# A change to a kernel

A Trainium2 kernel in raw Bass. Each change is traced through the code before it is run; then its result is given, and at the end why.

## The inputs

From the reference program:

~~~python
kernel_name = 'mk_adaln_ffn_d2_seqx_r8_7a10b1'
~~~

The reference program's inputs, by name, type and shape:

~~~text
x: float32 [128, 32, 128]
cond_8: float32 [128, 8]
L0_cond_W_base: float32 [128, 128]
L0_cond_b_base: float32 [128]
L0_cond_As: float32 [8, 16, 128]
L0_cond_Bs: float32 [8, 128, 16]
L0_ffn_weight: float32 [128, 128]
L0_ffn_gamma: float32 [128]
L0_ffn_beta: float32 [128]
L1_cond_skill_gate: float32 [8, 128, 512]
L1_cond_skill_up: float32 [8, 128, 512]
L1_cond_skill_down: float32 [8, 512, 128]
L1_cond_shared_gate: float32 [128, 512]
L1_cond_shared_up: float32 [128, 512]
L1_cond_shared_down: float32 [512, 128]
L1_ffn_w_gate: float32 [384, 128]
L1_ffn_w_up: float32 [384, 128]
L1_ffn_w_down: float32 [128, 384]
~~~

## The kernel

This version passes the check below. Parts that the changes do not touch are left out, as marked.

~~~python
from contextlib import ExitStack
import concourse.bass as bass
from concourse import mybir
F32 = mybir.dt.float32
F32R = mybir.dt.float32r
BF16 = mybir.dt.bfloat16
I32 = mybir.dt.int32
I16 = mybir.dt.int16
U16 = mybir.dt.uint16
U32 = mybir.dt.uint32
ALU = mybir.AluOpType
ACT = mybir.ActivationFunctionType
X = mybir.AxisListType.X
ADD, SUB, MUL = ALU.add, ALU.subtract, ALU.mult
T = 32
E = 8
SL = 8
NT = 39
NSLOT = SL * NT
XR = 4
RM = 12582912.0
J0 = 2
EARLY = J0 + 3
class Queue:
    def __init__(self, sem):
        self.sem, self.n, self.items = sem, 0, []
    def do(self, fn, *waits, sig=True):
        self.n += bool(sig)
        self.items.append((waits, fn, self.sem if sig else None, 1))
        return (self.sem, self.n)
    def dma(self, fn, sem, count, *waits):
        self.items.append((waits, fn, sem, 16))
        return (sem, 16 * count)
    def wait(self, *waits):
        self.items.append((waits, None, None, 0))
    def emit(self, eng):
        seen = {}
        for waits, fn, sem, by in self.items:
            for s, v in waits:
                if v > seen.get(s.name, 0):
                    eng.wait_ge(s, v)
                    seen[s.name] = v
            if fn is not None:
                ins = fn(eng)
                if sem is not None:
                    ins.then_inc(sem, by)
def program(nc, x, cond, Wb, bb, As, Bs, fw, gamma, beta, sg, su, sd, hg, hu, hd, wg, wu, wd, out):
    ctx = ExitStack()
    with ctx:
        base = 16512
        off = [base]
        def at(name, shape, dt, o=None):
            n = 2 if dt in (BF16, I16, U16) else 4
            for d in shape[1:]:
                n *= d
            n = (n + 31) // 32 * 32
            if o is None:
                o = off[0]
                off[0] += n
            assert o + n <= 229344, (name, o + n)
            return nc.alloc_sbuf_tensor_at(name, shape, dt, offset=o)
        def sem(name):
            return ctx.enter_context(nc.semaphore(name))
        ps = ctx.enter_context(nc.psum_tensor("ps", [128, 4096], F32))
        bank = [ps[:, 512 * i:512 * i + 512] for i in range(8)]
        X1 = at("X1", [128, T, 128], F32)
        identF = at("identF", [128, 128], F32)
        WQ = at("WQ", [128, 9, 128], F32)
        S = at("S", [128, 192], F32)
        S4 = at("S4", [128, 48], F32)
# ... lines 71 to 74 left out
        WD = at("WD", [128, 2, E * 512], F32R)
        Wr = at("Wr", [128, 3, 2, 2, 512], F32R)
        RX = off[0]
        XT = at("XT", [128, 2, T, 128], F32R)
        C = at("C", [128, T, 128], F32)
        RH = off[0]
# ... lines 81 to 84 left out
        RQ = off[0]
# ... lines 86 to 91 left out
        SD = at("SD", [128, 2, 512], F32R)
# ... lines 93 to 97 left out
        xTh = at("xTh", [128, 3, 512], F32R)
        xTl = at("xTl", [128, 3, 512], F32R)
        hs = at("hs", [128, 2, 512], F32)
        sq = at("sq", [128, 2, 512], F32)
        stg = at("stg", [128, 8, 512], F32)
        wbr = at("wbr", [128, 128], F32)
        asr = at("asr", [128, 128], F32)
        bsr = at("bsr", [128, 128], F32)
# ... lines 106 to 110 left out
        ones = at("ones", [128, 128], F32)
        tri = at("tri", [128, 128], F32)
        ctr = at("ctr", [128, 128], F32)
# ... lines 114 to 120 left out
        ST = at("ST", [128, 2, 8], F32)
        KC = at("KC", [128, 8], F32)
# ... lines 123 to 125 left out
        WbTh = at("WbTh", [128, 128], F32R)
        WbTl = at("WbTl", [128, 128], F32R)
        AsTh = at("AsTh", [128, 128], F32R)
        AsTl = at("AsTl", [128, 128], F32R)
        BT = at("BT", [128, 128], F32)
        w2T = at("w2T", [128, 128], F32)
        grow = at("grow", [1, 3, 128], F32)
        assert off[0] <= RQ
        wdr = at("wdr", [128, E, 512], F32, R1 + 32768)
        xnT = at("xnT", [128, T * 128], F32, RQ)
        qT = at("qT", [128, T * 128], BF16, RQ + 16384)
        X1w = X1[:, :, :].rearrange("p t c -> p (t c)")
# ... lines 138 to 141 left out
        U = at("U", [128, 3, 4096], F32, R1 + 49152)
        G = at("G", [128, 3, 4096], F32, RH)
# ... lines 144 to 148 left out
        wscr = nc.dram_tensor("wscr", (E * 128, 2048), F32, kind="Internal").ap()
        yscr = nc.dram_tensor("yscr", (SL * NT, 4096), F32, kind="Internal").ap()
        pe, act, dve, pool, sp = (Queue(sem(n)) for n in ("s_pe", "s_act", "s_dve", "s_pool", "s_sp"))
        def tr(o_, i_, id_):
            return lambda e: e.transpose(o_, i_, id_)
        def mm(o_, l, r, start, stop):
            return lambda e: e.matmul(o_, l, r, start=start, stop=stop, skip_group_check=True)
        def cp(o_, i_):
            return lambda e: e.tensor_copy(o_, i_)
        def acp(o_, i_, func=ACT.Copy, **kw):
            return lambda e: e.activation(o_, i_, func, **kw)
        def tt(o_, a, b, op):
            return lambda e: e.tensor_tensor(o_, a, b, op)
        def ts(o_, a, s1, s2, op0, op1=ALU.bypass):
            return lambda e: e.tensor_scalar(o_, a, s1, s2, op0, op1)
        def stt(o_, a, s, b, op0, op1):
            return lambda e: e.scalar_tensor_tensor(out=o_, in0=a, scalar=s, in1=b, op0=op0, op1=op1)
        def red(o_, i_, op, absv=False):
            return lambda e: e.tensor_reduce(o_, i_, X, op, apply_absolute_value=absv)
        def split(src, hi, lo, *waits, free=()):
            a = act.do(acp(hi, src), *waits, *free)
            return a, dve.do(tt(lo, src, hi.bitcast(F32), SUB), a, *waits, *free)
        s_in = [sem(f"s_in{i}") for i in range(8)]
        s_wst = [sem(f"s_wst{i}") for i in range(4)]
        s_stg = [sem(f"s_stg{i}") for i in range(8)]
        s_wd = [sem(f"s_wd{i}") for i in range(E)]
        l_x, l_stg, stg_free = [], {}, {}
        NG = 2 * E
        NR = NG + 3
        def load_w(n):
            b = n % 8
            if n < NG:
                src, dst, turned = (sg, su)[n % 2][n // 2], stg[:, b, :], False
            elif n < NR:
                src, dst, turned = (hg, hu, hd)[n - NG], stg[:, b, :], n == NR - 1
            else:
                src, dst, turned = sd[n - NR], wdr[:, n - NR, :], True
            if turned:
                src, dst = src.rearrange("(c p) h -> p c h", p=128), dst.rearrange("p (c h) -> p c h", c=4)
            if n < NR:
                l_stg[n] = sp.dma(lambda e: e.dma_start(dst, src), s_stg[b], n // 8 + 1, *opt(stg_free, n - 8))
            else:
                l_stg[n] = sp.dma(lambda e: e.dma_start(dst, src), s_wd[n - NR], 1)
        def opt(d, k):
            return (d[k],) if k in d else ()
        d_rm = dve.do(lambda e: e.memset(S4[:, 36:37], RM))
        d_one = dve.do(lambda e: e.memset(S4[0:1, 40:41], 1.0))
        RMC = S4[:, 36:37]
        l_cond = act.dma(lambda e: e.dma_start(S[:, 0:8], cond), s_in[0], 1)
        l_a0 = act.dma(lambda e: e.dma_start(asr[:, :], As.rearrange("e r c -> (e r) c")), s_in[1], 1)
        l_bs = act.dma(lambda e: e.dma_start(bsr[:, :].rearrange("o (e r) -> o e r", e=E), Bs.rearrange("e o r -> o e r")), s_in[4], 1)
        l_wb = act.dma(lambda e: e.dma_start(wbr[:, :], Wb), s_in[6], 1)
        act.do(acp(S[0:1, 15:16], S4[0:1, 40:41], ACT.Exp), d_one)
        for a_, b_ in ((0, 4), (4, 8), (8, 16), (16, 24), (24, 32)):
            k = sem(f"s_x{a_}")
            l = sp.dma(lambda e, a_=a_, b_=b_: e.dma_start(X1[:, a_:b_, :], x[:, a_:b_, :]), k, 1)
            l_x += [l] * ((b_ - a_) // 4)
        for k, v in enumerate((gamma, beta, bb)):
            l_gb = sp.dma(lambda e, k=k, v=v: e.dma_start(grow[0:1, k, :], v.rearrange("(a n) -> a n", a=1)), s_in[5], k + 1)
        load_w(0)
        load_w(1)
        l_fw = sp.dma(lambda e: e.dma_start(fwr[:, :], fw), s_in[2], 1)
        for n in range(2, 8):
            load_w(n)
        pool.do(lambda e: e.memset(identF[:, :], 0.0))
        pool.do(lambda e: e.memset(ones[:, :], 1.0))
        k_io8 = pool.do(lambda e: e.iota(ioi[:, :], pattern=[[1, NSLOT]], base=0, channel_multiplier=0))
        k_bc = pool.do(lambda e: e.iota(bcI[:, :], pattern=[[0, 1]], base=0, channel_multiplier=1))
        k0 = pool.do(lambda e: e.memset(tri[:, :], 1.0))
        k_id = pool.do(lambda e: e.affine_select(out=identF[:, :], in_=identF[:, :], compare_op=ALU.not_equal, fill=1.0,
                                                 base=0, pattern=[[-1, 128]], channel_multiplier=1), k0)
        k_tri = pool.do(lambda e: e.affine_select(out=tri[:, :], in_=tri[:, :], compare_op=ALU.is_gt, fill=0.0,
                                                  base=0, pattern=[[1, 128]], channel_multiplier=-1), k0)
        k_ctr = pool.do(ts(ctr[:, :], identF[:, :], 1.0, -1.0 / 128, MUL, ADD), k_id)
        k_kc = pool.do(lambda e: e.memset(KC[:, 0:4], -0.5))
        k_kd = pool.do(lambda e: e.memset(KC[:, 4:5], 1.0 / 128))
        nw, nd = 0, NR
        w_out = {}
        def split_w(count):
            nonlocal nw, nd
            for n in range(nw, min(nw + count, NR)):
                b = n % 8
                if n < NG:
                    hi, lo, free = wst[:, n % 4, 0, :], wst[:, n % 4, 1, :], opt(w_out, n - 4)
                else:
                    m = n - NG
                    hi, lo, free = (SHh[m][:, :], SHl[m][:, :], ()) if m < 2 else (SD[:, 0, :], SD[:, 1, :], ())
                a = act.do(acp(hi, stg[:, b, :]), l_stg[n], *free)
                stg_free[n] = pool.do(tt(lo, stg[:, b, :], hi.bitcast(F32), SUB), a)
                if n < NG:
                    w_out[n] = sp.dma(lambda e, n=n: e.dma_start(
                        wscr[128 * (n // 2):128 * (n // 2) + 128, 1024 * (n % 2):1024 * (n % 2) + 1024],
                        wst[:, n % 4, :, :].bitcast(F32).rearrange("p a h -> p (a h)")), s_wst[n % 4], n // 4 + 1, stg_free[n])
                if n + 8 < NR:
                    load_w(n + 8)
                elif nd < NR + E:
                    load_w(nd)
                    nd += 1
                nw = n + 1
        def split_d(e_):
            ws = slice(512 * e_, 512 * e_ + 512)
            hi, lo = WD[:, 0, ws], WD[:, 1, ws]
            a = act.do(acp(hi, wdr[:, e_, :]), l_stg[NR + e_])
            return pool.do(tt(lo, wdr[:, e_, :], hi.bitcast(F32), SUB), a)
        tok = {}
        def route():
            b = dve.do(lambda e: e.tensor_reduce(S[:, 12:13], S[:, 0:8], X, ALU.max, negate=True), l_cond)
            c_e = act.do(acp(S[:, 16:24], S[:, 0:8], ACT.Exp, bias=S[:, 12:13], scale=1.0, accum_out=S[:, 13:14]), b)
            a = dve.do(ts(w2r[:, :].rearrange("b (e r) -> b e r", e=E),
                          S[:, 0:8].rearrange("b (e a) -> b e a", a=1).broadcast_to([128, E, 16]), 2.0, None, MUL), l_cond)
            p_ = pe.do(tr(bank[6][:, 384:512], w2r[:, :], identF[:, :]), a, k_id)
            tok["w2"] = dve.do(cp(w2T[:, :], bank[6][:, 384:512]), p_)
            d_ = dve.do(lambda e: e.reciprocal(S[:, 14:15], S[:, 13:14]), c_e)
            d_ = dve.do(ts(S[:, 16:24], S[:, 16:24], S[:, 14:15], None, MUL), d_)
            a = dve.do(cp(iof[:, :], ioi[:, :]), k_io8)
            d_ = dve.do(lambda e: e.max(S[:, 24:32], S[:, 16:24]), d_)
            yield
            d_i = dve.do(lambda e: e.max_index(sidx[:, :], S[:, 24:32], S[:, 16:24]), d_)
            d_ = dve.do(tt(S[:, 32:33], S[:, 24:25], S[:, 25:26], ADD), d_)
            dve.do(cp(S[:, 40:42], sidx[:, 0:2]), d_i)
            d_ = dve.do(lambda e: e.reciprocal(S[:, 33:34], S[:, 32:33]), d_)
            d2 = (dve.sem, dve.n - 1)
# ... lines 271 to 274 left out
            d4 = dve.do(tt(S[:, 64:72], S[:, 48:56], S[:, 56:64], ADD), d3)
            tok["w01"] = dve.do(stt(S[:, 38:40], S[:, 34:36], 1.0 / 12, S[:, 36:38], MUL, ADD), d_)
            yield True
            pe.do(mm(bank[6][:, 0:8], tri[:, :], S[:, 64:72], True, True), d4, k_tri, sig=False)
            p_ = pe.do(mm(bank[6][:, 8:16], ones[:, :], S[:, 64:72], True, True))
            yield True
            dve.do(cp(S[:, 72:80], bank[6][:, 0:8]), p_)
            d_ = dve.do(ts(S[:, 80:88], bank[6][:, 8:16], 1.0 / SL, 0.5 - 0.5 / SL, MUL, ADD), p_)
            yield
            d_f = dve.do(red(S[:, 10:11], fwr[:, :], ADD, True), l_fw)
            d_ = dve.do(ts(S[:, 80:88], S[:, 80:88], RM, RM, ADD, SUB), d_)
            yield
            d_ = dve.do(cp(S[:, 88:96], S[:, 80:88]), d_)
            yield
            for i in range(1, E):
                d_ = dve.do(tt(S[:, 88 + i:89 + i], S[:, 87 + i:88 + i], S[:, 88 + i:89 + i], ADD), d_)
                yield
            d_ = dve.do(tt(S[:, 96:104], S[:, 88:96], S[:, 80:88], SUB), d_)
            d5 = dve.do(ts(etF[:, 0:NT], iof[0:1, 0:NT], S[0:1, 88:89], None, ALU.is_ge))
            yield
            d_ = dve.do(stt(S[:, 96:104], S[:, 96:104], float(SL), S[:, 72:80], MUL, ADD), d_)
            yield True
            p_f = pe.do(mm(bank[6][:, 16:17], ones[:, :], S[:, 10:11], True, True), d_f)
            for i in range(1, E - 1):
                yield
                d5 = dve.do(stt(etF[:, 0:NT], iof[0:1, 0:NT], S[0:1, 88 + i:89 + i], etF[:, 0:NT], ALU.is_ge, ADD), d5)
                if i < 3:
# ... lines 302 to 306 left out
                if i == 4:
                    for p in range(4):
                        tok["sidx"] = dve.do(ts(sidx[:, 2 * p:2 * p + 2], S[:, 42:44], 4.0, float(p), MUL, ADD), d_)
            yield
            dve.do(ts(tmpP[:, :], iof[:, :], S[:, 42:43], None, ALU.is_equal), d_)
            dve.do(ts(etI[:, 0, 0:NT], etF[:, 0:NT], 512.0, None, MUL), d5)
            tok["et"] = dve.do(ts(etI[:, 1, 0:NT], etF[:, 0:NT], 128.0, None, MUL), d5)
            yield True
            dve.do(cp(bcF[:, :], bcI[:, :]), k_bc)
            d_P = dve.do(stt(Pm[:, :], iof[:, :], S[:, 43:44], tmpP[:, :], ALU.is_equal, ADD), (dve.sem, dve.n - 1))
            yield
            d_ = dve.do(ts(S[:, 44:45], bank[6][:, 16:17], 0.7 / 16384, None, MUL), p_f)
            yield
            d6 = dve.do(ts(S[:, 45:46], S[:, 44:45], -1.0, None, MUL), d_)
            dve.do(ts(tpos[:, :], fwr[:, :], S[:, 44:45], None, ALU.is_gt), d_)
            yield
            d_ = dve.do(ts(tneg[:, :], fwr[:, :], S[:, 45:46], None, ALU.is_lt), d6)
            yield True
            p_ = pe.do(mm(bank[6][0:1, 0:NSLOT], bcF[:, :], Pm[:, :], True, True), d_P)
            d7 = dve.do(tt(tsc[:, :], tpos[:, :], tneg[:, :], ADD), d_)
            d_ = dve.do(tt(tpos[:, :], tpos[:, :], tneg[:, :], SUB), d_)
            yield
            d7 = dve.do(red(S[:, 46:47], tsc[:, :], ADD), d7)
            yield
            d_ = dve.do(tt(tsc[:, :], tpos[:, :], fwr[:, :], MUL), d7)
            yield
            d_ = dve.do(red(S[:, 47:48], tsc[:, :], ADD), d_)
            yield True
            tok["ord"] = dve.do(cp(ordI[:, :], bank[6][0:1, 0:NSLOT]), p_)
            pe.do(mm(bank[6][:, 18:20], ones[:, :], S[:, 46:48], True, True), d_, tok["ord"], sig=False)
            p_ = pe.do(tr(bank[6][:, 384:512], tpos[:, :], identF[:, :]), tok["w2"])
            yield True
            d_ = dve.do(ts(S[:, 140:141], bank[6][:, 18:19], 1.0, None, ALU.max), p_)
            tok["tern"] = dve.do(cp(tern[:, :], bank[6][:, 384:512]), p_)
            yield
            d_ = dve.do(lambda e: e.reciprocal(S[:, 141:142], S[:, 140:141]), d_)
            yield
            tok["alpha"] = dve.do(tt(S[:, 142:143], S[:, 141:142], bank[6][:, 19:20], MUL), d_)
        routing = route()
        held = False
        def fill(k=1):
            nonlocal held
            for _ in range(k):
                if not held:
                    held = bool(next(routing, True))
        fill(1)
        A0, A1, AZ, AV, AR = (bank[0], bank[1]), bank[2], bank[3], bank[4], (bank[5], bank[7])
        a_xh, d_xl, d_hs, p_h, p_z, p_v, p_r = {}, {}, {}, {}, {}, {}, {}
        a_sq, a_zg, d_v, k_rs, d_xn, a_be, d_red = {}, {}, {}, {}, {}, {}, {}
        a_ws, d_ws = {}, {}
        def cols(j):
            return slice(512 * j, 512 * j + 512)
        SPLITS = (2, 2, 2, 2, 2, 2, 2, 2, 0, 3, 0, 0)
        for n in range(12):
            i, held = n, False
            if i < 8:
                for t in range(4):
                    p_ = pe.do(tr(A0[i % 2][:, 128 * t:128 * t + 128], X1[:, 4 * i + t, :], identF[:, :]),
                               l_x[i], k_id, *opt(d_xl, i - 2), sig=(t == 3))
                a_xh[i] = act.do(acp(xTh[:, i % 3, :], A0[i % 2]), p_, *opt(p_z, i - 3))
                d_xl[i] = dve.do(tt(xTl[:, i % 3, :], A0[i % 2], xTh[:, i % 3, :].bitcast(F32), SUB), a_xh[i], *opt(p_z, i - 3))
            if n == 0:
                p_ = pe.do(tr(bank[7][:, 128:256], asr[:, :], identF[:, :]), l_a0)
                a_ws[1] = act.do(acp(AsTh[:, :], bank[7][:, 128:256]), p_)
                d_ws[1] = dve.do(tt(AsTl[:, :], bank[7][:, 128:256], AsTh[:, :].bitcast(F32), SUB), a_ws[1])
            if n == 1:
                p_ = pe.do(mm(bank[5][:, 0:128], wbr[:, :], ctr[:, :], True, True), l_wb, k_ctr)
                a_ws[0] = act.do(acp(WbTh[:, :], bank[5][:, 0:128]), p_)
                d_ws[0] = dve.do(tt(WbTl[:, :], bank[5][:, 0:128], WbTh[:, :].bitcast(F32), SUB), a_ws[0])
                for k in range(3):
                    p_ = pe.do(mm(AZ[:, k:k + 1], grow[0:1, k, :], S4[0:1, 40:41], True, True), l_gb, d_one, sig=(k == 2))
                d_ = dve.do(cp(S[:, 8:10], AZ[:, 0:2]), p_)
                d_bb = dve.do(cp(S[:, 143:144], AZ[:, 2:3]), p_)
            i = n - 4
            if 0 <= i < 8:
                a_be[i] = act.do(acp(xnT[:, cols(i)], xnT[:, cols(i)], ACT.Identity, bias=S[:, 9:10]), d_xn[i])
            i = n - 2
            if 0 <= i < 8:
                b = i % 3
                pe.do(mm(AZ, WbTh[:, :], xTh[:, b, :], True, False), a_ws[0], a_bc, *opt(a_zg, i - 1), sig=False)
                pe.do(mm(AZ, WbTl[:, :], xTh[:, b, :], False, False), d_ws[0], sig=False)
                pe.do(mm(AZ, WbTh[:, :], xTl[:, b, :], False, False), sig=False)
                p_z[i] = pe.do(mm(AZ, BT[:, :], hs[:, i % 2, :], False, True), a_bt, d_hs[i])
                a_sq[i] = act.do(acp(sq[:, i % 2, :], AZ, ACT.Square, bias=KC[:, 5:6]), p_z[i], *opt(p_v, i - 2))
                a_zg[i] = act.do(acp(xnT[:, cols(i)], AZ, ACT.Identity, scale=S[:, 8:9], bias=KC[:, 6:7]), p_z[i], d_gb)
            fill(2)
            i = n - 1
            if 0 <= i < 8:
                b = i % 3
                pe.do(mm(A1, AsTh[:, :], xTh[:, b, :], True, False), a_xh[i], d_ws[1], *opt(d_hs, i - 1), sig=False)
                pe.do(mm(A1, AsTl[:, :], xTh[:, b, :], False, False), sig=False)
                p_h[i] = pe.do(mm(A1, AsTh[:, :], xTl[:, b, :], False, True), d_xl[i])
                d_hs[i] = dve.do(tt(hs[:, i % 2, :].rearrange("p (t b) -> p t b", t=4), A1.rearrange("p (t b) -> p t b", t=4),
                                    w2T[:, :].rearrange("p (a b) -> p a b", a=1).broadcast_to([128, 4, 128]), MUL),
                                 p_h[i], tok["w2"], *opt(p_z, i - 2))
            if n == 1:
                p_ = pe.do(mm(AV[:, 0:128], bsr[:, :], ctr[:, :], True, True), l_bs)
                a_bt = act.do(acp(BT[:, :], AV[:, 0:128]), p_)
                p_ = pe.do(mm(AZ[:, 8:9], ctr[:, :], S[:, 143:144], True, True), d_bb)
                a_bc = act.do(acp(KC[:, 5:6], AZ[:, 8:9]), p_)
                d_gb = dve.do(tt(KC[:, 6:7], KC[:, 5:6], S[:, 8:9], MUL), a_bc)
            i = n - 4
            if 0 <= i < 8:
                d_red[i] = dve.do(red(S[:, 184 + i:185 + i], xnT[:, cols(i)], ALU.max, True), a_be[i])
            fill(3)
            i = n - 2
            if 0 <= i < 8:
                for t in range(4):
                    p_v[i] = pe.do(mm(AV[:, t:t + 1], sq[:, i % 2, 128 * t:128 * t + 128], KC[:, 4:5], True, True),
                                   a_sq[i], k_kd, *opt(d_v, i - 1), sig=(t == 3))
                d_v[i] = dve.do(ts(ST[:, i % 2, 0:4], AV[:, 0:4], 1.0, 1e-5, MUL, ADD), p_v[i], *opt(k_rs, i - 2))
                k_rs[i] = pool.do(tt(ST[:, i % 2, 4:8], ST[:, i % 2, 0:4], KC[:, 0:4], ALU.pow), d_v[i], k_kc, *opt(p_r, i - 2))
            i = n - 3
            if 0 <= i < 8:
                B = AR[i % 2]
                for t in range(4):
                    p_r[i] = pe.do(mm(B[:, 128 * t:128 * t + 128], ST[:, i % 2, 4 + t:5 + t].broadcast_to([128, 128]),
                                      identF[:, :], True, True), k_rs[i], a_bc, d_gb, *opt(d_xn, i - 2), sig=(t == 3))
                d_xn[i] = dve.do(tt(xnT[:, cols(i)], B, xnT[:, cols(i)], MUL), p_r[i], a_zg[i])
            split_w(SPLITS[n])
            fill(4)
            if n == 4:
                sp.dma(lambda e: e.dma_start(WQ[:, 0:3, :], wu.rearrange("(k p) h -> p k h", p=128)), s_in[3], 1)
                sp.dma(lambda e: e.dma_start(WQ[:, 3:6, :], wg.rearrange("(k p) h -> p k h", p=128)), s_in[3], 2)
                l_r9 = sp.dma(lambda e: e.dma_start(WQ[:, 6:9, :], wd.rearrange("p (k i) -> p k i", k=3)), s_in[3], 3)
        for _ in routing:
            pass
        act.do(acp(S[:, 11:12], S[:, 13:14], ACT.Gelu_apprx_tanh))
        k_wm = (pool.sem, pool.n)
        a_wm = (act.sem, act.n)
        d_w01, d_sidx, d_ord, d_et = tok["w01"], tok["sidx"], tok["ord"], tok["et"]
        d_ = dve.do(red(S[:, 180:181], S[:, 184:192], ALU.max), *d_red.values())
        def turn_max(src, B, d_):
            return pe.do(tr(B[0:1, 0:128], src, identF[:, :]), d_)
        def top_max(B, k, p_):
            return dve.do(red(S4[0:1, 41 + k:42 + k], B[0:1, 0:128], ALU.max), p_)
        def spread_max(B, k, d_):
            return pe.do(mm(B[:, 128:129], S4[0:1, 40:41].broadcast_to([1, 128]), S4[0:1, 41 + k:42 + k], True, True), d_, d_one)
        def keep_warm(k, B, w_, x_, *waits):
            for _ in range(k):
                pe.do(mm(B, w_, x_, True, True), *waits, sig=False)
        def allmax(src, B, k, d_, *busy):
            def warm(i):
                if busy:
                    keep_warm(busy[0][i], *busy[1:])
            warm(0)
            p_ = turn_max(src, B, d_)
            warm(1)
            p_ = spread_max(B, k, top_max(B, k, p_))
            warm(2)
            return p_
        k_ = allmax(S[:, 180:181], bank[6], 0, d_, (12, 1, 7), bank[2], WbTh[:, :], xTh[:, 0, :])
        d_ = dve.do(ts(S[:, 182:183], bank[6][:, 128:129], 1e-8, 1.0 / 127, ALU.max, MUL), k_)
        dve.do(lambda e: e.reciprocal(S[:, 183:184], S[:, 182:183]), d_)
        d_sa = dve.do(tt(S[:, 180:181], S[:, 182:183], S[:, 142:143], MUL), d_)
# ... lines 462 to 464 left out
        def quant(j):
            c = slice(512 * j, 512 * j + 512)
            a_q[j] = act.do(acp(xnT[:, c], xnT[:, c], ACT.Identity, scale=S[:, 183:184], bias=RMC), d_sa, d_rm)
            d_qt[j] = dve.do(ts(qT[:, c], xnT[:, c], RM, None, SUB), a_q[j], *lastA)
        def product(j):
            c = slice(512 * j, 512 * j + 512)
            for t in range(4):
                p_ = pe.do(mm(bank[5 + j % 3][:, 128 * t:128 * t + 128], qT[:, c][:, 128 * t:128 * t + 128], tern[:, :],
                              True, True), d_qt[j], *opt(fP, j - 3), sig=(t == 3))
            p_q[j] = p_
        def add_x(j):
            xj = X1w[:, 512 * j:512 * j + 512]
            d_q[j] = dve.do(stt(xj, bank[5 + j % 3], S[:, 180:181], xj, MUL, ADD), p_q[j])
        d_xt = []
        def turn_x(j):
            B = bank[5 + j % 3]
            for t in range(4):
                p_ = pe.do(tr(B[:, 128 * t:128 * t + 128], X1[:, 4 * j + t, :], identF[:, :]),
                           d_q[j], sig=(t == 3))
            hi, lo = (XT[:, a, 4 * j:4 * j + 4, :].rearrange("p t b -> p (t b)") for a in range(2))
            a = act.do(acp(hi, B), p_, *lastA, k_wm, d_ord)
            d_ = dve.do(tt(lo, B, hi.bitcast(F32), SUB), a)
            fP[j] = d_
            d_xt.append(d_)
        BG, BU, BY, BX = (bank[0], bank[1]), (bank[2], bank[3]), (bank[4], bank[5]), (bank[6], bank[7])
        fG, fU, fY, fX = [lastA, lastA], [lastA, lastA], [lastA, lastA], [(), ()]
        HK = 4 * J0
# ... lines 492 to 494 left out
        def place(n):
            return (n if n < HK else n + 2) % 4
        def shared_up(n, *free):
            j, q, b = n // 4, n % 4, n % 2
            xh, xl = (XT[:, a, 4 * j:4 * j + 4, :].rearrange("p t b -> p (t b)") for a in range(2))
            ws = slice(128 * q, 128 * q + 128)
            for m, B in ((0, BG[b]), (1, BU[b])):
                pe.do(mm(B, SHh[m][:, ws], xh, True, False), d_xt[j], k_wm, a_wm, *(fG[b], fU[b])[m], sig=False)
                pe.do(mm(B, SHl[m][:, ws], xh, False, False), sig=False)
                p_up[n] = pe.do(mm(B, SHh[m][:, ws], xl, False, True))
                if m == 0:
                    a_up[n] = act.do(acp(Gb[:, b, :], B, ACT.Gelu_apprx_tanh), p_up[n], *opt(d_hb, n - 2), *free)
                    fG[b] = (a_up[n],)
        def shared_hidden(n, *free):
            d_hb[n] = dve.do(tt(HbS[:, place(n), :], Gb[:, n % 2, :], BU[n % 2], MUL), p_up[n], a_up[n], *opt(h_lo, n - 4), *free)
            fU[n % 2] = (d_hb[n],)
        def shared_split(n, eng, *free):
            a = act.do(acp(Hh[:, place(n), :], HbS[:, place(n), :]), d_hb[n], *opt(p_dn, n - 4), *free)
            h_lo[n] = eng.do(tt(Hl[:, place(n), :], HbS[:, place(n), :], Hh[:, place(n), :].bitcast(F32), SUB), a)
        def flat(A, j, a=0, b=4):
            return A[:, 4 * j + a:4 * j + b, :].rearrange("p t c -> p (t c)")
# ... lines 516 to 530 left out
        def expert_of(i):
            def ld(e):
                reg[i] = e.value_load(etI[0:1, 0, i:i + 1], min_val=0, max_val=7 * 512)
            pe.items.append(((d_et,), ld, None, 0))
        s_wr = [sem(f"s_wr{k}") for k in range(3)]
        l_wr, p_unit = {}, {}
        def load_tile(i):
            def ld(e):
                regw[i] = e.value_load(etI[0:1, 1, i:i + 1], min_val=0, max_val=7 * 128)
            sp.items.append(((d_et,), ld, None, 0))
            l_wr[i] = sp.dma(lambda e: e.dma_start(
                Wr[:, i % 3, :, :, :].bitcast(F32).rearrange("p m a h -> p (m a h)"), wscr[bass.ds(regw[i], 128), :]),
                s_wr[i % 3], i // 3 + 1, *(w_out.values() if i == 2 else ()), *((k_wd,) if i == 0 else ()), *opt(p_unit, i - 3))
        expert_of(0)
        def shared_first(n):
            if n < HK:
                shared_up(n, *free1)
                shared_hidden(n, *free1)
            if 1 <= n <= HK:
                shared_split(n - 1, pool if n - 1 < 4 else dve, *free1)
            if 2 <= n < HK + 2:
                shared_down(n - 2)
# ... lines 553 to 573 left out
            def wide(c):
                return c.rearrange("p (q a) -> p q a", a=1).broadcast_to([128, 36, 32])
# ... lines 576 to 596 left out
        def fetch(i):
            def ld(e):
                regb[i] = nc.values_load_multi_w_load_instructions(
                    ordI[0:1, SL * i:SL * i + SL], engines=(mybir.EngineType.Pool,), min_val=0, max_val=127)[1]
            pool.items.append(((d_ord,), ld, None, 0))
            for s in range(SL):
                k_xg[i] = pool.do(lambda e, s=s: e.tensor_copy(
                    xg[:, i % XR, :, T * s:T * s + T], XT[:, :, :, bass.ds(regb[i][s], 1)].rearrange("p a t o -> p a (t o)")),
                    *first, *opt(p_unit, i - XR), sig=(s == SL - 1))
# ... lines 606 to 623 left out
        def split_h(i):
            b = i % 2
            for u in range(2):
                hi, lo = (A[:, 2 * b + u, :] for A in (Hh, Hl))
                a = act.do(acp(hi, HbS[:, u, :]), d_h[i, u], *fH[b])
                h_split[i, u] = dve.do(tt(lo, HbS[:, u, :], hi.bitcast(F32), SUB), a)
        s_y = [sem(f"s_y{k}") for k in range(4)]
        y_tok = [None] * 4
        def half(q, h):
            return slice(256 * (q % 2) + 128 * h, 256 * (q % 2) + 128 * h + 128)
        def down(i):
            b, r = i % 2, i % 4
            for h in range(2):
                Z = BY[b][:, 256 * h:256 * h + 256]
# ... lines 638 to 647 left out
        def sum_y(i, p_):
            b, r = i % 2, i % 4
            for h in range(2):
                d_ = dve.do(red(Yb[:, r, h, :].rearrange("p (n a) -> p n a", a=1),
                                BY[b][:, 256 * h:256 * h + 256].rearrange("p (a n) -> p n a", a=2), ADD), p_, *fYb[r])
            y_tok[r] = sp.dma(lambda e, i=i, r=r: e.dma_start(
                yscr[SL * i:SL * i + SL, :].rearrange("(r s) (t h) -> (s t) r h", r=2, t=T), Yb[:, r, :, :]), s_y[r], i // 4 + 1, d_)
            fYb[r] = (y_tok[r],)
            fY[b] = (d_,)
# ... lines 657 to 685 left out
        for p in (2, 3, 0, 1):
            s_g = sem(f"s_g{p}")
            for k, D in enumerate((G0, G1)):
                l_g[p] = pool.dma(lambda e, k=k, D=D, p=p: e.indirect_dma_start(
                    out=D[:, 8 * p:8 * p + 8, :].rearrange("p t c -> p (t c)"), out_offset=None,
                    in_=yscr.rearrange("n (q c) -> (n q) c", q=4),
                    in_offset=bass.IndirectOffsetOnAxis(ap=sidx[:, 2 * p + k:2 * p + k + 1], axis=0)), s_g, k + 1)
        def weigh(j):
            k_g[j] = act.do(acp(flat(G0, j), flat(G0, j), ACT.Identity, scale=S[:, 38:39]), l_g[j // 2], d_w01)
            d_k[j] = dve.do(stt(flat(G0, j), flat(G1, j), S[:, 39:40], flat(G0, j), MUL, ADD), k_g[j])
        def turn_k(j):
            nonlocal fK
            for t in range(4):
                p_ = pe.do(tr(BX[1][:, 128 * t:128 * t + 128], G0[:, 4 * j + t, :], identF[:, :]), d_k[j], *fK, sig=(t == 3))
            if j < EARLY:
                d_y[j] = dve.do(tt(flat(C, j), BX[1], flat(C, j), ADD), p_, d_y[j])
                fK = (d_y[j],)
            else:
                a_k[j] = act.do(acp(flat(C, j), BX[1]), p_)
                fK = (a_k[j],)
        def largest_c(j):
            d_c.append(dve.do(red(S[:, 184 + j:185 + j], flat(C, j), ALU.max, True), d_y[j]))
        fK = fX[1]
        def turn_wf(g_):
            nonlocal d_wf
            for q in range(3):
                p_ = pe.do(tr(BX[0][:, 128 * q:128 * q + 128], WQ[:, 3 * g_ + q, :], identF[:, :]), *fX[0], *opt(a_wf, g_ - 1),
                           *((d_wf,) if d_wf else ()), tok["wq"], sig=(q == 2))
            src = BX[0][:, 0:384]
            if g_ == 2:
                a_wf[g_] = act.do(acp(WFd[:, :, :].rearrange("p k c -> p (k c)"), src), p_)
                return
            h_ = WFh[:, 3 * g_:3 * g_ + 3, :].rearrange("p k c -> p (k c)")
            l_ = WFl[:, 3 * g_:3 * g_ + 3, :].rearrange("p k c -> p (k c)")
            a_wf[g_], d_wf = split(src, h_, l_, p_)
        a_wf, d_wf = {}, None
        weighs = {16: 5, 18: 6, 20: 7, 22: 0, 24: 1, 25: 2, 27: 3, 28: 4}
        turns = {n + 2: j for n, j in weighs.items()}
        largest = {25: (0,), 26: (5,), 27: (1,), 28: (2,), 30: (3, 6), 31: (4,)}
        for n in range(HK, 34):
            if HK + 2 <= n < 32:
                shared_up(n)
                shared_hidden(n, *moe_done)
            if HK + 1 < n <= 32:
                shared_split(n - 1, dve if n < 17 or n > 30 else pool, *(moe_done if n - 1 >= HK + 2 else (p_down[NT - 2],)))
            if n >= HK + 2:
                shared_down(n - 2)
            if n in turns:
                turn_k(turns[n])
            if n in (11, 12, 13):
                turn_wf(n - 11)
            if n in weighs:
                weigh(weighs[n])
            if n in largest:
                for j in largest[n]:
                    largest_c(j)
        largest_c(7)
# ... lines 743 to 746 left out
        def col(k):
            return S[:, k:k + 1]
        def slot(s):
            return ps[:, 1024 * s:1024 * s + 1024]
        def sloti(s):
            return slot(s).bitcast(I32)
        Uf = U[:, :, :].rearrange("p k n -> p (k n)")
        Gf = G[:, :, :].rearrange("p k n -> p (k n)")
        def pc(p):
            return slice(1024 * p, 1024 * p + 1024)
        d_ = dve.do(red(col(TMP), S[:, 184:192], ALU.max), *d_c)
        k_ = allmax(col(TMP), bank[7], 1, d_, (7, 1, 8), bank[0], SHh[0][:, 0:128], XT[:, 0, 0:4, :].rearrange("p t b -> p (t b)"))
        d_ = dve.do(ts(col(SX), bank[7][:, 128:129], 1.0 / 32767, 1e-12, MUL, ALU.max), k_)
        d_ix = dve.do(lambda e: e.reciprocal(col(IX), col(SX)), d_)
        d_sxq = dve.do(ts(col(SXQ), col(SX), 1.0 / 32767, None, MUL), d_)
        xch, xcl = {}, {}
        def quant_c(j):
# ... lines 764 to 767 left out
            else:
                c_ = act.do(acp(C_i[:, cs], flat(C, j), ACT.Identity, scale=col(IX)), d_ix, *end2)
            if j == 0:
                xch[j] = act.do(acp(XCh[:, cs], C_i[:, cs]), c_)
# ... lines 772 to 780 left out
        def piece(q, jp):
            return 4 * q + jp
        def products(w_, q, jp, s):
            wh, wl = WFh[:, 3 * w_ + q, :], WFl[:, 3 * w_ + q, :]
            for h in range(2):
                j, B = 2 * jp + h, bank[2 * s + h]
                cs = slice(512 * j, 512 * j + 512)
                pe.do(mm(B, wh, XCh[:, cs], True, False), xch[j], d_wf, *fs[s], sig=False)
                pe.do(mm(B, wl, XCh[:, cs], False, False), sig=False)
                p_ = pe.do(mm(B, wh, XCl[:, cs], False, True), xcl[j])
            return p_
        def unit(q, jp, s):
            p_, p = products(1, q, jp, s), piece(q, jp)
            a = act.do(acp(Gf[:, pc(p)], slot(s)), p_, *end2)
            fs[s] = (a,)
            return p, a
        def largest_of(D, p, m, tok_):
            return dve.do(red(S[:, m + p:m + p + 1], D[:, pc(p)], ALU.max, True), tok_)
        def scale_of(sc, iv, mx, p_):
            d_ = dve.do(ts(col(sc), mx, col(SXQ), 1e-12, MUL, ALU.max), p_, d_sxq)
            d_ = dve.do(lambda e: e.reciprocal(col(iv), col(sc)), d_)
            return dve.do(tt(col(iv), col(iv), col(SX), MUL), d_)
# ... lines 803 to 813 left out
        HALF = {"a": slice(0, 512), "b": slice(512, 1024)}
        ON_POOL = (0, 2, 4, 6, 8)
# ... lines 816 to 819 left out
        def up_unit(k):
            p_u[k] = products(0, *order[k], k % 2)
        def up_out(k):
            p = piece(*order[k])
            a_u[k] = act.do(acp(Uf[:, pc(p)], slot(k % 2)), p_u[k], *end2)
            fs[k % 2] = (a_u[k],)
            if k == 11:
                slots.append(1)
        def up_max(k):
            p = piece(*order[k])
            u_red[p] = largest_of(Uf, p, UM, a_u[k])
        def gate_q(p):
            of[p] = slots.pop(0)
            a_g[p] = act.do(acp(sloti(of[p]), Gf[:, pc(p)], ACT.Identity, scale=col(IG)), tk["ig"], *fs[of[p]])
        def gate_s(p, h=""):
            c = HALF.get(h, slice(0, 1024))
            a_s[p, h] = act.do(acp(tS[:, p % 4, c], sloti(of[p])[:, c], ACT.Sigmoid, scale=col(SG_)), a_g[p], *opt(k_t, (p - 4, "")))
        def gate_t(p, h=""):
            c = HALF.get(h, slice(0, 1024))
            k_t[p, h] = pool.do(ts(t_i[:, p % 4, c], tS[:, p % 4, c], 65536.0, 0.0, MUL, ADD), a_s[p, h], *opt(d_y2, (p - 4, "")))
        def gate_y(p, h=""):
            c = HALF.get(h, slice(0, 1024))
            d_y2[p, h] = dve.do(tt(Gf[:, pc(p)][:, c], sloti(of[p])[:, c], t_i[:, p % 4, c], MUL), k_t[p, h], a_g[p])
            if h != "a":
                slots.append(of[p])
                fs[of[p]] = (d_y2[p, h],)
        def gate_max(p, h=""):
            m = G2M + p + (h == "b")
            tk["y"] = dve.do(red(S[:, m:m + 1], Gf[:, pc(p)][:, HALF.get(h, slice(0, 1024))], ALU.max, True), d_y2[p, h])
        def u_q(p):
            k_u[p] = pool.do(ts(U_i[:, pc(p)], Uf[:, pc(p)], col(IU), 0.0, MUL, ADD), tk["iu"], p_u[11])
        def u_f(p):
            k_f[p] = pool.do(ts(Uf[:, pc(p)], U_i[:, pc(p)], 1.0, 0.0, MUL, ADD), k_u[p])
        def prod_q(p):
            of[p] = slots.pop(0)
            a_f[p] = act.do(acp(sloti(of[p]), Gf[:, pc(p)], ACT.Identity, scale=col(I2)), d_i2, *fs[of[p]])
        def prod_copy(p):
            a_f[p] = act.do(acp(Gf[:, pc(p)], sloti(of[p])), a_f[p])
            fs[of[p]] = (a_f[p],)
            slots.append(of[p])
        def prod(p):
            if p in ON_POOL:
                o_[p] = pool.do(tt(Gf[:, pc(p)], Gf[:, pc(p)], Uf[:, pc(p)], MUL), a_f[p], k_f[p])
                return
            o_[p] = dve.do(tt(Gf[:, pc(p)], sloti(of[p]), U_i[:, pc(p)], MUL), a_f[p], k_u[p])
            fs[of[p]] = (o_[p],)
            slots.append(of[p])
        def prod_max(p):
            tk["o"] = largest_of(Gf, p, OM, o_[p])
        def gate_turn():
            pe.wait(*fs[3])
            tk["p"] = turn_max(col(MXG), bank[7], d_gm)
        def gate_top():
            tk["p"] = top_max(bank[7], 2, tk["p"])
        def gate_spread():
            tk["p"] = spread_max(bank[7], 2, tk["p"])
        def gate_scale():
            tk["ig"] = scale_of(SG_, IG, bank[7][:, 128:129], tk["p"])
            d_ = dve.do(ts(col(SGQ), col(SG_), 1.0 / 65536, None, MUL), tk["ig"])
            tk["sgr"] = dve.do(ts(col(SGR), col(SGQ), 1.0 / 32767, None, MUL), d_)
        def up_red():
            tk["u"] = dve.do(red(col(MXU), S[:, UM:UM + 12], ALU.max), *u_red.values())
        def up_turn():
            pe.wait(*fs[0])
            tk["u"] = turn_max(col(MXU), bank[1], tk["u"])
        def up_top():
            tk["u"] = top_max(bank[1], 3, tk["u"])
        def up_spread():
            tk["u"] = spread_max(bank[1], 3, tk["u"])
        def up_scale():
            tk["iu"] = scale_of(SU, IU, bank[1][:, 128:129], tk["u"])
            fs[0] = (tk["iu"],)
            slots.append(0)
# ... lines 893 to 896 left out
        def run(text):
            for k in text.split():
                if k in alone:
                    alone[k]()
                elif k[-1] in "ab":
                    steps[k[0]](int(k[1:-1]), k[-1])
                else:
                    steps[k[0]](int(k[1:]))
# ... lines 905 to 911 left out
        d_ = dve.do(red(col(MX2), S[:, G2M:G2M + 13], ALU.max), tk["y"])
        p_ = allmax(col(MX2), bank[7], 4, d_)
        d_s2 = dve.do(ts(col(S2), bank[7][:, 128:129], col(SGR), 1e-12, MUL, ALU.max), p_, tk["sgr"])
        d_ = dve.do(lambda e: e.reciprocal(col(I2), col(S2)), d_s2)
# ... lines 916 to 923 left out
        d_ = tk["o"]
        wx = (bank[0], WFh[:, 0, :], WFh[:, 0:4, :].rearrange("p k c -> p (k c)"))
        keep_warm(3, *wx, d_near, *fs[0])
        d_ = dve.do(red(col(MX3), S[:, OM:OM + 12], ALU.max), d_)
        p_ = allmax(col(MX3), bank[7], 5, d_, (0, 0, 4), *wx)
        d_ = dve.do(ts(col(S3), bank[7][:, 128:129], col(SGR), 1e-12, MUL, ALU.max), p_, d_i3)
        d_ = dve.do(lambda e: e.reciprocal(col(RC), col(S3)), d_)
# ... lines 931 to 933 left out
        def home(j, t):
            return bank[0 if (j, t // 2) == (7, 1) else j]
        def quant_o(j):
            cs = slice(512 * j, 512 * j + 512)
            for q in (slice(0, 1), slice(1, 2), slice(2, 3)) if j < 1 else (slice(0, 3),):
                if (j, q.start) == (0, 1):
                    a = pool.do(ts(O_i[:, q, cs], G[:, q, cs], col(I3), 0.0, MUL, ADD), d_s)
                else:
                    a = act.do(acp(O_i[:, q, cs], G[:, q, cs], ACT.Identity, scale=col(I3)), d_s)
                eng = pool if j % 2 else dve
                o_[j] = eng.do(ts(G[:, q, cs], O_i[:, q, cs], 1.0, 0.0, MUL, ADD), a)
                if j < 1 and q.start:
                    keep_warm(3 - q.start, *wx, a)
        def down_o(j):
            for t in range(4):
                c1 = slice(512 * j + 128 * t, 512 * j + 128 * t + 128)
                for q in range(3):
                    p_o[j, t] = pe.do(mm(home(j, t)[:, 128 * t:128 * t + 128], G[:, q, c1], WFd[:, q, :], q == 0, q == 2),
                                      o_[j], a_wf[2], *((d_o[0],) if j == 7 else ()), sig=(q == 2 and t % 2))
        def add_o(j):
            w = 2 if j == 7 else 4
            for t in range(0, 4, w):
                cs = slice(512 * j + 128 * t, 512 * j + 128 * (t + w))
                z = home(j, t)[:, 128 * t:128 * (t + w)]
                d_o[j] = dve.do(stt(X1w[:, cs], z, col(S3), X1w[:, cs], MUL, ADD), p_o[j, t + w - 1])
                l_o[j] = sp.dma(lambda e, cs=cs, t=t, w=w: e.dma_start(
                    out[:, 4 * j + t:4 * j + t + w, :].rearrange("p t c -> p (t c)"), X1w[:, cs]),
                    s_ob[j % 4], j // 4 + 1 + (t > 0), d_o[j])
# ... lines 962 to 971 left out
        def _(e):
            sp.emit(e)
        @block.gpsimd
        def _(e):
            pool.emit(e)
        @block.scalar
        def _(e):
            act.emit(e)
        @block.vector
        def _(e):
            dve.emit(e)
        @block.tensor
        def _(e):
            pe.emit(e)
_INS = ['x', 'cond_8', 'L0_cond_W_base', 'L0_cond_b_base', 'L0_cond_As', 'L0_cond_Bs', 'L0_ffn_weight', 'L0_ffn_gamma',
        'L0_ffn_beta', 'L1_cond_skill_gate', 'L1_cond_skill_up', 'L1_cond_skill_down', 'L1_cond_shared_gate',
        'L1_cond_shared_up', 'L1_cond_shared_down', 'L1_ffn_w_gate', 'L1_ffn_w_up', 'L1_ffn_w_down']
def kernel(**inputs):
# ... lines 990 to 995 left out
    for name in _INS:
        a = _np.ascontiguousarray(inputs[name])
        arrays[f"in_{name}_dram"] = a
        args.append(nc.dram_tensor(f"in_{name}_dram", a.shape, _mybir.dt.from_np(a.dtype), kind="ExternalInput").ap())
    args.append(nc.dram_tensor("out_0_dram", (128, 32, 128), _mybir.dt.float32, kind="ExternalOutput").ap())
# ... lines 1001 to 1004 left out
~~~

## The check

Each version is built for the chip and then run in the instruction-level simulator with its race detector on. The run must end, and the outputs must be finite and agree with the reference within bounds. A version can fail by a data race, a semaphore race, a deadlock, NaN or inf, wrong values, a read of memory that it has not written, or a refusal by the build. The simulator fills memory that was never written with NaN and refuses most reads of bytes that still belong to an earlier tile.

## Change 1, to the kernel above

~~~diff
--- before.py
+++ after.py
@@ -196,8 +196,8 @@
         RMC = S4[:, 36:37]
         l_cond = act.dma(lambda e: e.dma_start(S[:, 0:8], cond), s_in[0], 1)
         l_a0 = act.dma(lambda e: e.dma_start(asr[:, :], As.rearrange("e r c -> (e r) c")), s_in[1], 1)
+        l_wb = act.dma(lambda e: e.dma_start(wbr[:, :], Wb), s_in[6], 1)
         l_bs = act.dma(lambda e: e.dma_start(bsr[:, :].rearrange("o (e r) -> o e r", e=E), Bs.rearrange("e o r -> o e r")), s_in[4], 1)
-        l_wb = act.dma(lambda e: e.dma_start(wbr[:, :], Wb), s_in[6], 1)
         act.do(acp(S[0:1, 15:16], S4[0:1, 40:41], ACT.Exp), d_one)
         for a_, b_ in ((0, 4), (4, 8), (8, 16), (16, 24), (24, 32)):
             k = sem(f"s_x{a_}")
@@ -333,15 +333,15 @@
             d_ = dve.do(red(S[:, 47:48], tsc[:, :], ADD), d_)
             yield True
             tok["ord"] = dve.do(cp(ordI[:, :], bank[6][0:1, 0:NSLOT]), p_)
-            pe.do(mm(bank[6][:, 18:20], ones[:, :], S[:, 46:48], True, True), d_, tok["ord"], sig=False)
+            pe.do(mm(bank[6][:, 320:322], ones[:, :], S[:, 46:48], True, True), d_, sig=False)
             p_ = pe.do(tr(bank[6][:, 384:512], tpos[:, :], identF[:, :]), tok["w2"])
             yield True
-            d_ = dve.do(ts(S[:, 140:141], bank[6][:, 18:19], 1.0, None, ALU.max), p_)
+            d_ = dve.do(ts(S[:, 140:141], bank[6][:, 320:321], 1.0, None, ALU.max), p_)
             tok["tern"] = dve.do(cp(tern[:, :], bank[6][:, 384:512]), p_)
             yield
             d_ = dve.do(lambda e: e.reciprocal(S[:, 141:142], S[:, 140:141]), d_)
             yield
-            tok["alpha"] = dve.do(tt(S[:, 142:143], S[:, 141:142], bank[6][:, 19:20], MUL), d_)
+            tok["alpha"] = dve.do(tt(S[:, 142:143], S[:, 141:142], bank[6][:, 321:322], MUL), d_)
         routing = route()
         held = False
         def fill(k=1):
@@ -356,7 +356,35 @@
         a_ws, d_ws = {}, {}
         def cols(j):
             return slice(512 * j, 512 * j + 512)
-        SPLITS = (2, 2, 2, 2, 2, 2, 2, 2, 0, 3, 0, 0)
+        def hidden(i):
+            if 0 <= i < 8:
+                b = i % 3
+                pe.do(mm(A1, AsTh[:, :], xTh[:, b, :], True, False), a_xh[i], d_ws[1], *opt(d_hs, i - 1), sig=False)
+                pe.do(mm(A1, AsTl[:, :], xTh[:, b, :], False, False), sig=False)
+                p_h[i] = pe.do(mm(A1, AsTh[:, :], xTl[:, b, :], False, True), d_xl[i])
+                d_hs[i] = dve.do(tt(hs[:, i % 2, :].rearrange("p (t b) -> p t b", t=4), A1.rearrange("p (t b) -> p t b", t=4),
+                                    w2T[:, :].rearrange("p (a b) -> p a b", a=1).broadcast_to([128, 4, 128]), MUL),
+                                 p_h[i], tok["w2"], *opt(p_z, i - 2))
+        def rows():
+            for k in range(3):
+                p_ = pe.do(mm(AZ[:, k:k + 1], grow[0:1, k, :], S4[0:1, 40:41], True, True), l_gb, d_one, sig=(k == 2))
+            d_ = dve.do(cp(S[:, 8:10], AZ[:, 0:2]), p_)
+            d_bb = dve.do(cp(S[:, 143:144], AZ[:, 2:3]), p_)
+            p_ = pe.do(mm(AV[:, 0:128], bsr[:, :], ctr[:, :], True, True), l_bs)
+            tok["bt"] = act.do(acp(BT[:, :], AV[:, 0:128]), p_)
+            p_ = pe.do(mm(AZ[:, 8:9], ctr[:, :], S[:, 143:144], True, True), d_bb)
+            tok["bc"] = act.do(acp(KC[:, 5:6], AZ[:, 8:9]), p_)
+            tok["gb"] = dve.do(tt(KC[:, 6:7], KC[:, 5:6], S[:, 8:9], MUL), tok["bc"])
+        def norm_in(i):
+            if 0 <= i < 8:
+                b = i % 3
+                pe.do(mm(AZ, WbTh[:, :], xTh[:, b, :], True, False), a_ws[0], tok["bc"], *opt(a_zg, i - 1), sig=False)
+                pe.do(mm(AZ, WbTl[:, :], xTh[:, b, :], False, False), d_ws[0], sig=False)
+                pe.do(mm(AZ, WbTh[:, :], xTl[:, b, :], False, False), sig=False)
+                p_z[i] = pe.do(mm(AZ, BT[:, :], hs[:, i % 2, :], False, True), tok["bt"], d_hs[i])
+                a_sq[i] = act.do(acp(sq[:, i % 2, :], AZ, ACT.Square, bias=KC[:, 5:6]), p_z[i], *opt(p_v, i - 2))
+                a_zg[i] = act.do(acp(xnT[:, cols(i)], AZ, ACT.Identity, scale=S[:, 8:9], bias=KC[:, 6:7]), p_z[i], tok["gb"])
+        SPLITS = (0, 2, 2, 3, 3, 2, 2, 2, 0, 3, 0, 0)
         for n in range(12):
             i, held = n, False
             if i < 8:
@@ -373,38 +401,17 @@
                 p_ = pe.do(mm(bank[5][:, 0:128], wbr[:, :], ctr[:, :], True, True), l_wb, k_ctr)
                 a_ws[0] = act.do(acp(WbTh[:, :], bank[5][:, 0:128]), p_)
                 d_ws[0] = dve.do(tt(WbTl[:, :], bank[5][:, 0:128], WbTh[:, :].bitcast(F32), SUB), a_ws[0])
-                for k in range(3):
-                    p_ = pe.do(mm(AZ[:, k:k + 1], grow[0:1, k, :], S4[0:1, 40:41], True, True), l_gb, d_one, sig=(k == 2))
-                d_ = dve.do(cp(S[:, 8:10], AZ[:, 0:2]), p_)
-                d_bb = dve.do(cp(S[:, 143:144], AZ[:, 2:3]), p_)
             i = n - 4
             if 0 <= i < 8:
                 a_be[i] = act.do(acp(xnT[:, cols(i)], xnT[:, cols(i)], ACT.Identity, bias=S[:, 9:10]), d_xn[i])
-            i = n - 2
-            if 0 <= i < 8:
-                b = i % 3
-                pe.do(mm(AZ, WbTh[:, :], xTh[:, b, :], True, False), a_ws[0], a_bc, *opt(a_zg, i - 1), sig=False)
-                pe.do(mm(AZ, WbTl[:, :], xTh[:, b, :], False, False), d_ws[0], sig=False)
-                pe.do(mm(AZ, WbTh[:, :], xTl[:, b, :], False, False), sig=False)
-                p_z[i] = pe.do(mm(AZ, BT[:, :], hs[:, i % 2, :], False, True), a_bt, d_hs[i])
-                a_sq[i] = act.do(acp(sq[:, i % 2, :], AZ, ACT.Square, bias=KC[:, 5:6]), p_z[i], *opt(p_v, i - 2))
-                a_zg[i] = act.do(acp(xnT[:, cols(i)], AZ, ACT.Identity, scale=S[:, 8:9], bias=KC[:, 6:7]), p_z[i], d_gb)
+            if n == 2:
+                hidden(1)
+                rows()
+            if n >= 2:
+                norm_in(n - 2)
             fill(2)
-            i = n - 1
-            if 0 <= i < 8:
-                b = i % 3
-                pe.do(mm(A1, AsTh[:, :], xTh[:, b, :], True, False), a_xh[i], d_ws[1], *opt(d_hs, i - 1), sig=False)
-                pe.do(mm(A1, AsTl[:, :], xTh[:, b, :], False, False), sig=False)
-                p_h[i] = pe.do(mm(A1, AsTh[:, :], xTl[:, b, :], False, True), d_xl[i])
-                d_hs[i] = dve.do(tt(hs[:, i % 2, :].rearrange("p (t b) -> p t b", t=4), A1.rearrange("p (t b) -> p t b", t=4),
-                                    w2T[:, :].rearrange("p (a b) -> p a b", a=1).broadcast_to([128, 4, 128]), MUL),
-                                 p_h[i], tok["w2"], *opt(p_z, i - 2))
-            if n == 1:
-                p_ = pe.do(mm(AV[:, 0:128], bsr[:, :], ctr[:, :], True, True), l_bs)
-                a_bt = act.do(acp(BT[:, :], AV[:, 0:128]), p_)
-                p_ = pe.do(mm(AZ[:, 8:9], ctr[:, :], S[:, 143:144], True, True), d_bb)
-                a_bc = act.do(acp(KC[:, 5:6], AZ[:, 8:9]), p_)
-                d_gb = dve.do(tt(KC[:, 6:7], KC[:, 5:6], S[:, 8:9], MUL), a_bc)
+            if n != 2:
+                hidden(n - 1)
             i = n - 4
             if 0 <= i < 8:
                 d_red[i] = dve.do(red(S[:, 184 + i:185 + i], xnT[:, cols(i)], ALU.max, True), a_be[i])
@@ -421,7 +428,7 @@
                 B = AR[i % 2]
                 for t in range(4):
                     p_r[i] = pe.do(mm(B[:, 128 * t:128 * t + 128], ST[:, i % 2, 4 + t:5 + t].broadcast_to([128, 128]),
-                                      identF[:, :], True, True), k_rs[i], a_bc, d_gb, *opt(d_xn, i - 2), sig=(t == 3))
+                                      identF[:, :], True, True), k_rs[i], tok["bc"], tok["gb"], *opt(d_xn, i - 2), sig=(t == 3))
                 d_xn[i] = dve.do(tt(xnT[:, cols(i)], B, xnT[:, cols(i)], MUL), p_r[i], a_zg[i])
             split_w(SPLITS[n])
             fill(4)
@@ -721,7 +728,7 @@
         a_wf, d_wf = {}, None
         weighs = {16: 5, 18: 6, 20: 7, 22: 0, 24: 1, 25: 2, 27: 3, 28: 4}
         turns = {n + 2: j for n, j in weighs.items()}
-        largest = {25: (0,), 26: (5,), 27: (1,), 28: (2,), 30: (3, 6), 31: (4,)}
+        largest = {25: (0,), 26: (5,), 27: (1,), 28: (2,), 30: (3,), 32: (6, 4)}
         for n in range(HK, 34):
             if HK + 2 <= n < 32:
                 shared_up(n)
~~~

### Trace

1. The hunks, in order.
 - Act DMA order: `l_wb` (`s_in[6]`, `wbr`) now precedes `l_bs` (`s_in[4]`, `bsr`).
 - `route`: the two-column sum moves from `bank[6][:, 18:20]` to `bank[6][:, 320:322]`. Its wait on `tok["ord"]` goes, and the two readers follow to columns 320 and 321.
 - New helpers `hidden`, `rows`, `norm_in`. Tokens `a_bt`, `a_bc`, `d_gb` become `tok["bt"]`, `tok["bc"]`, `tok["gb"]`.
 - `SPLITS` becomes (0,2,2,3,3,2,2,2,0,3,0,0).
 - Loop body: at n=2, `hidden(1)` and `rows()` precede `norm_in(0)`. `hidden(n-1)` runs after `fill(2)` for every other n.
 - `p_r` waits use the new token names.
 - `largest`: maxima 6 and 4 move to n=32.

2. DMA swap. Does any waiter rely on the order? `wbr` is read under `l_wb` = (s_in[6], 16) and `bsr` under `l_bs` = (s_in[4], 16). Each semaphore carries one DMA, and the full 16 means that the data has landed. The swap leaves both waits exact.

3. Route, columns first. NSLOT = 8·39 = 312. The order matmul writes `bank[6][0:1, 0:312]`, the new sum writes 320:322, and the transpose writes 384:512. The bytes are disjoint, and 322 < 512 stays inside the bank. Both readers, `S[:, 140:141]` and `S[:, 142:143]`, were moved too. `S[:, 140:141]` waits on `p_`, the following transpose, and matmuls complete in program order.

4. Route, ordering. Is anything left between the DVE read of the bank and the PE write? The queue pieces are:
 - DVE: `red(S[:, 47:48], ...)`, token v, held in `d_`.
 - DVE: `tok["ord"] = dve.do(cp(ordI[:, :], bank[6][0:1, 0:NSLOT]), p_)`, token v+1. Here `p_` is the older order matmul.
 - PE: `mm(bank[6][:, 320:322], ones, S[:, 46:48])`, waiting on `d_` = v only.
 - PE: transpose to 384:512, waiting on `tok["w2"]`, an early value.
 `emit` adds only listed waits, so nothing makes PE wait for v+1.

5. Could an earlier PE wait cover v+1? The `ord` copy and the sum are traced in the same generator segment, with no PE item between them. A PE item traced before this segment can only name DVE values at or below v. PE therefore gets no cover. In the other direction, the copy waits for the old `p_`, not for the new sum. The copy and the sum are unordered both ways.

6. Does disjointness of columns save the pair? The copy reads partition 0, quadrant 0, of bank 6. The sum writes all 128 partitions of bank 6, quadrant 0 included. The Trainium skill's PSUM page says that a TensorE write and a VectorE read in one bank and quadrant collide even at disjoint columns, and that guarding must go by bank × quadrant. When v arrives, the DVE copy of 312 columns and the PE sum both become ready, so overlap is the natural timing. The transpose into 384:512 of the same bank follows without that cover as well; earlier it stood behind the `tok["ord"]` wait in PE order. This is a bank conflict.

7. Check of the neighbours in bank 6. `mm(bank[6][:, 0:8])` waits on `d4`, traced after the `w2T` copy, so the early read is done. The sum at 16:17 waits on `d_f`, traced after both copies out of 0:16. Those accesses are ordered by bank; the pair in step 4 is the one that lost its order. Near the end, `home(j, t)` puts the second half of piece 7 in bank 0 while the first half is being read from bank 7, which agrees with a bank-level discipline.

8. `rows()` at n=2. `l_gb` is (s_in[5], 48), all three rows. AZ is bank 3: three one-column products, DVE reads `AZ[:, 0:2]` and `AZ[:, 2:3]`, then `AZ[:, 8:9]` is written after `d_bb`, which follows both reads. ACT reads it under `tok["bc"]`. `norm_in(0)` starts its bank 3 group with a wait on `tok["bc"]`. AV (bank 4) is read by ACT under `tok["bt"]`; the first `AV[:, t]` product waits on `a_sq[0]`, later in the ACT queue. `KC[:, 6:7]` is written under `tok["gb"]` and `a_zg` waits for it. `S[:, 9:10]` is written before that and first read at n=4.

9. `hidden`. n=1 gives hidden(0); n=2 gives hidden(1) before norm_in(0); n=3 gives hidden(2) after norm_in(1). hidden(1) needs `a_xh[1]`, `d_xl[1]`, `d_ws[1]` and `d_hs[0]`, all made by the end of n=1. It writes `hs[:, 1]`, which has no earlier reader. hidden(2) overwrites `hs[:, 0]` and finds `p_z[0]`. The last trip, n=8, gives hidden(7) after norm_in(6), and norm_in(7) at n=9 uses it. No cycle appears: `tok["w2"]` comes from `fill(1)` before the loop.

10. Does every new name have a writer before its read? `tok["bc"]`, `tok["bt"]` and `tok["gb"]` are set at n=2 immediately before `norm_in(0)`, and `p_r` reads `tok["bc"]` and `tok["gb"]` from n=3. The local `d_bb` is used inside `rows` only, so the names resolve.

11. `SPLITS`. Running totals are 0,2,4,7,10,12,14,16,16,19. 19 = NR, and the total through n=7 is 16 as before, so the `SHh`, `SHl` and `SD` splits stay at n=9. A trip of three uses `wst` slots n%4 under `opt(w_out, n - 4)`. Reloads of `stg` wait on `stg_free`, set just before `load_w(n + 8)`. The counts hold.

12. `largest`. Turns fall at n = 18,20,22,24,26,27,29,30 for j = 5,6,7,0,1,2,3,4. Maximum 4 at n=32 follows its turn at 30; maximum 3 at 30 follows 29. The body of `shared_down`, which supplies the final `d_y[6]`, is left out; its last piece-6 call is at n=29. All eight maxima are traced before the reduction over `*d_c`.

13. Weighing. The restructured loop, the splits and the maxima keep their tokens. The dropped `tok["ord"]` wait leaves PE writing bank 6 while DVE may read it, unordered on every schedule. Values would probably be right if only bytes counted, and that is the remaining chance of a pass. The forecast is a PSUM bank conflict between the `ordI` copy and the sum at columns 320:322, reported as a data race.

Verdict before the run: it fails with a data race (chance of passing: 14 in 100).

### Result

The version failed with a data race.

~~~text
PsumBankConflict: PSUM bank conflict (core 0): DVE READ(ps) and the earlier PE WRITE(ps) both use PSUM bank 6, partitions 0-31, and nothing orders them: the earlier instruction is PE instruction #124 and engine DVE is only synchronized with PE instructions through #118.
Prior Instruction I-7936 :  PE Matmult out=[dt.float32@ps_set+3456:[[4096, 128], [1, 128]]] in=[dt.float32@identF_50_set:[[128, 128], [1, 128]], dt.float32@tpos_88_set:[[128, 128], [1, 128]]] start_tensor_calc=True stop_tensor_calc=True is_transpose=True tile_size=(128, 128) tile_position=(0, 0)  update:S[s_pe]++1
Current Instruction I-6582 : DVE TensorCopy out=[dt.int32@ordI_55_set:[[312, 1], [1, 312]]] in=[dt.float32@ps_set+3072:[[4096, 1], [1, 312]]]  update:S[s_dve]++1
~~~

## Trying a fix

Steps 4 to 6 found it. The message's PE #124 is the `tpos` transpose at 3456 = 3072 + 384, queued behind the unguarded sum. The DVE read at 3072 is the 312-column `ordI` copy. DVE has seen PE only through #118.

~~~diff
--- before.py
+++ after.py
@@ -334,5 +334,5 @@
             yield True
             tok["ord"] = dve.do(cp(ordI[:, :], bank[6][0:1, 0:NSLOT]), p_)
-            pe.do(mm(bank[6][:, 320:322], ones[:, :], S[:, 46:48], True, True), d_, sig=False)
+            pe.do(mm(bank[6][:, 320:322], ones[:, :], S[:, 46:48], True, True), d_, tok["ord"], sig=False)
             p_ = pe.do(tr(bank[6][:, 384:512], tpos[:, :], identF[:, :]), tok["w2"])
             yield True
~~~

The sum again waits for the `ordI` copy, and the transpose stands behind it in the PE queue, so both bank 6 writes follow the read. The copy waits only for the earlier order matmul, so no cycle arises, and no count changes. The new columns, loop order, splits and maxima stay. The risk is a later fault in those parts that the early stop hid, likely in left-out lines; the printed waits hold. Chance of passing: 88 in 100.

The patched version passed the check.

The run confirms that the one wait is enough: the copy now precedes both writes into bank 6, so the patch cures the fault; the patched version was not run on a chip. It gives up one part of the change, the overlap of the sum and the transpose with the `ordI` copy. The column move stays, but no longer spares a wait. The other hunks passed only together, and no run tested one alone.

## Why change 1 failed

The rule that decides the case is that a TensorE write and a VectorE read of one bank and quadrant must be ordered whatever the columns. It comes from the Trainium skill's PSUM page. Before the change, the wait on `tok["ord"]` ordered the sum directly and the transpose through PE's queue. By that page an overlap on a chip raises `PSUM_COLLISION` and can corrupt the read; chip: not run.

The trace in hindsight. The forecast was right, and steps 4 to 6 decided it. Some details were false, without effect on the conclusion. Step 4 numbers the copy v+1. A `yield True` stands between the reduction and the copy, so the main loop puts DVE and PE items between them: the copy's value is higher than v+1. For the same reason step 6 is wrong that v's arrival makes the copy and the sum ready, since the copy must also wait its turn behind those DVE items, and the sum behind those PE items.

Step 4 led with the sum, while the message names the transpose; step 6 had already noted that the transpose lost its cover. Step 7 left out one bank 6 pair: the order matmul waits on `d_P`, but the read of `bank[6][:, 16:17]` is traced after `d_P`, so its order must come from other PE waits across a `yield True`. Step 12 rested partly on the left-out `shared_down`. The patched version keeps the new loop, `rows`, `SPLITS` and `largest`, so its pass settles the doubts of steps 8 to 12 for the simulator.

To carry over. When a PSUM result moves to other columns of its bank and a wait is dropped with it, check every PE write that stood behind that wait, later ones on the queue included, against reads and writes by other engines in the same bank and 32-partition quadrant.
